# A change to a kernel

A Trainium2 kernel in raw Bass. Each change is traced through the code before it is run; then its result is given, and at the end why.

## The inputs

From the reference program:

~~~python
kernel_name = 'mk_vit_tower_d2_tok_img768_r4_bd6747'
~~~

The reference program's inputs, by name, type and shape:

~~~text
x: float32 [16, 3, 96, 96]
L0_tok_ln_gamma: float32 [3840]
L0_tok_ln_beta: float32 [3840]
L0_tok_W: float32 [192, 3840]
L0_tok_b: float32 [192]
L0_attn_Wqkv: float32 [576, 192]
L0_attn_Wproj: float32 [192, 192]
L0_attn_bproj: float32 [192]
L0_attn_s_q: float32 []
L0_attn_s_k: float32 []
L0_attn_s_v: float32 []
L0_attn_s_attn: float32 []
L0_attn_s_after: float32 []
L0_ffn_router_w: float32 [192, 8]
L0_ffn_router_b: float32 [8]
L0_ffn_w1: float32 [8, 192, 512]
L0_ffn_w2: float32 [8, 192, 512]
L0_ffn_w3: float32 [8, 512, 192]
L1_attn_ln1_w: float32 [192]
L1_attn_ln1_b: float32 [192]
L1_attn_ln2_w: float32 [192]
L1_attn_ln2_b: float32 [192]
L1_attn_in_proj_w: float32 [902, 192]
L1_attn_conv_w: float32 [512, 4]
L1_attn_conv_b: float32 [512]
L1_attn_dt_bias: float32 [6]
L1_attn_A_log: float32 [6]
L1_attn_D_skip: float32 [6]
L1_attn_ssm_norm_w: float32 [384]
L1_attn_out_proj_w: float32 [192, 384]
L1_attn_fc1_w: float32 [768, 192]
L1_attn_fc2_w: float32 [192, 384]
L1_ffn_router_w: float32 [8, 192]
L1_ffn_Wg: float32 [8, 768, 192]
L1_ffn_Wu: float32 [8, 768, 192]
L1_ffn_Wd: float32 [8, 192, 768]
~~~

## The kernel

This version passes the check below. Parts that the changes do not touch are left out, as marked.

~~~python
from contextlib import ExitStack
import numpy as np
import concourse.bass as bass
from concourse import mybir
ALU = mybir.AluOpType
ACT = mybir.ActivationFunctionType
F32 = mybir.dt.float32
BF16 = mybir.dt.bfloat16
I32 = mybir.dt.int32
U32 = mybir.dt.uint32
AX = mybir.AxisListType
P = 128
IMGS, CH, SIDE, PATCH = 16, 3, 96, 16
GRID = SIDE // PATCH
NTOK = GRID * GRID
T = IMGS * NTOK
TT = (T + P - 1) // P
TPAD = TT * P
LAST = T - (TT - 1) * P
D, DH, DM = 192, 96, 2
HB = IMGS // 2 * NTOK
WIN = GRID + 1
NWIN = IMGS * WIN * WIN
NCH = CH * 2 * 4
NALL = NCH + CH * 2
RING = 12
KTOK = PATCH * PATCH * CH * 5
PAIRS = IMGS // 2
HEADS, HD = 12, 16
HH = HEADS // 2
QLO, QHI, AHI = -4.0, 3.0, 7.0
MAGIC = 12582912.0
EPS = 1e-5
E = 8
SSH, SSD, SSN = 6, 64, 64
DI = SSH * SSD
DC = 4
HP = DI // P
SEG = NTOK + DC - 1
# ... lines 40 to 42 left out
WARM_START, WARM_SCORES, WARM_SORTED, WARM_NORM = 8, 12, (7, 7), 14
WEFF = (3, 6, 9, 12)
TILE_BANK = (4, 5, 6, 7, 1)
SUMS = 8
N_CONST = 38
W2 = 2 * HH * NTOK
SEGW = SSH * NTOK
def token_sums(eng, first, src, row, tot, step):
    w = src.rearrange("p y (r x) -> p (y r) x", x=WIN)
    step(eng.tensor_tensor(row.rearrange("p y r x -> p (y r) x"), w[:, :, 0:GRID], w[:, :, 1:WIN], ALU.add))
    r = row.rearrange("p y (b r) x -> p y b (r x)", r=WIN)
    t = tot[:, 0:T].rearrange("p (b n) -> p b n", n=NTOK)
    step(eng.tensor_tensor(t, r[:, 0, :, 0:NTOK], r[:, 0, :, GRID:GRID + NTOK], ALU.add))
    step(eng.tensor_tensor(t, t, r[:, 1, :, 0:NTOK], ALU.add))
    step(eng.tensor_tensor(t, t, r[:, 1, :, GRID:GRID + NTOK], ALU.add))
    for wy in range(2):
        for xh in range(2):
            half = slice(64 * xh, 64 * xh + 64)
            c = src[half, 1 - wy].rearrange("p (b r x) -> p b r x", r=WIN, x=WIN)
            c = c[:, :, wy:wy + GRID, 1 - xh:1 - xh + GRID]
            th = tot[half, 0:T].rearrange("p (b r x) -> p b r x", r=GRID, x=GRID)
            step(eng.tensor_tensor(th, th, c, ALU.add))
def build(nc, A, out):
    with ExitStack() as ctx:
        def sb(name, shape, dt=F32, scope=ctx):
            return scope.enter_context(nc.sbuf_tensor(name, shape, dt))
        ps = ctx.enter_context(nc.psum_tensor("ps", [P, 8, 512], F32))
        def row_of(b, n, parts=P):
            return ps[0:parts, b:b + n, :].rearrange("p b n -> p (b n)")
        def two_halves(b, parts=P):
            return ps[0:parts, b:b + 2, 0:HB]
        def scratch(name, rows, cols, dt):
            return nc.dram_tensor(name, (rows, cols), dt, kind="Internal").ap()
# ... lines 76 to 80 left out
        ones = sb("ones", [P, P])
        onesb = sb("onesb", [P, P], BF16)
        earlier = sb("earlier", [P, P], BF16)
# ... lines 84 to 89 left out
        inv_k = sb("inv_k", [P, 1])
        eps_t = sb("eps_t", [P, 1])
# ... lines 92 to 105 left out
        tok_b = sb("tok_b", [1, D])
# ... lines 107 to 120 left out
        arena = ExitStack()
        xp = sb("xp", [P, RING, TPAD], scope=arena)
# ... lines 123 to 127 left out
        xn = sb("xn", [P, TT, D])
        xt = sb("xt", [DH, DM, TPAD])
        xtp = sb("xtp", [DH, DM, IMGS, 64])
        st6 = sb("st6", [P, TT, 6])
        mv = sb("mv", [P, TT, 2])
        std = sb("std", [P, TT])
        rstd = sb("rstd", [P, TT])
# ... lines 135 to 161 left out
        arena = ExitStack()
        xw = sb("xw", [P, CH, 2, NWIN], scope=arena)
        xsq = sb("xsq", [P, CH, 2, NWIN], scope=arena)
        xsum = sb("xsum", [P, 2, NWIN], scope=arena)
        wall = sb("wall", [P, NALL, D], scope=arena)
        weff = sb("weff", [P, NCH, D], scope=arena)
        wug = sb("wug", [P, CH * 2, D], scope=arena)
        gam = sb("gam", [P, NALL], scope=arena)
        bet = sb("bet", [P, NALL], scope=arena)
        row = sb("row", [P, 2, 2, IMGS * WIN, GRID], scope=arena)
        tot = sb("tot", [P, 2, TPAD], scope=arena)
        acc = sb("acc", [P, 3, D], scope=arena)
        s12 = sb("s12", [P, 2, D], scope=arena)
        mom = sb("mom", [P, TT, 2], scope=arena)
        negmu = sb("negmu", [P, TT], scope=arena)
        pstd = sb("pstd", [P, TT], scope=arena)
        prstd = sb("prstd", [P, TT], scope=arena)
        var = sb("var", [P, TT], scope=arena)
        arena.close()
        arena = ExitStack()
# ... lines 182 to 198 left out
        arena = ExitStack()
# ... lines 200 to 209 left out
        arena = ExitStack()
        xn2 = sb("xn2", [P, TT, D], scope=arena)
# ... lines 212 to 229 left out
        x2 = xn2
        ft, sgf = yt, ysq
        S = {n: ctx.enter_context(nc.semaphore(n)) for n in """
            d_gam d_x0 d_x0b d_w0b d_wub d_x1 d_x2 d_w0 d_w1 d_w2 d_wu d_att d_ssm d_tx d_out
            d_xg0 d_xg1 d_xg2 d_xg3 d_xg4 d_w12a d_w12b d_w3a d_w3b d_ya d_yb d_yg d_yg2
            g_const g_pad g_sq a_beta g_wout g_hb g_ssm
            v_c v_rs v_top a_cv a_dtr a_ssr v_wug v_weff v_st v_acc v_h v_bn v_mv v_xn v_xt v_qe v_ki v_vi v_pre v_clip v_oi v_ot
            v_var v_lg v_oh v_te v_gt v_ht v_cv v_u v_one g_mix a_root v_id v_src v_inv v_la g_av v_gm v_mix v_dtx v_ys v_yz
            v_x2 v_fc v_cs
            a_sq a_xp a_s12 a_std a_xt a_qf a_vf a_at a_of a_ot a_ex a_gt a_sg a_y a_cp a_z a_xs a_dt
# ... lines 240 to 245 left out
        MOE = (dict(n=M1_TILES, hid=M1_H, k=1, w12=A["m1_w12"], w3=A["m1_w3"], before=0),
               dict(n=M2_TILES, hid=M2_H, k=2, w12=A["m2_w12"], w3=A["m2_w3"], before=M1_TILES))
        for r in MOE:
            q = r["n"] // 4
            r["groups"] = [(0, 1), (1, q), (q, 2 * q), (2 * q, 3 * q), (3 * q, 4 * q)]
            r["group_of"] = [i for i, (lo, hi) in enumerate(r["groups"]) for _ in range(lo, hi)]
        N_ATT, N_SSM, N_FIRST = 16 * 7, 16 * 13, 10
        block = ctx.enter_context(nc.Block())
        @block.sync
        def _(sp):
            def load(dst, src, s):
                sp.dma_start(dst, src).then_inc(S[s], 16)
            load(gam[:], A["gam"], "d_gam")
            load(bet[:], A["bet"], "d_gam")
# ... lines 260 to 278 left out
                def expert(j):
                    return sp.value_load(te[0:1, bass.ds(j, 1)], min_val=0, max_val=E - 1)
                def up_weights(e, b):
                    sp.dma_start(w12[b][:, :, 0:2 * hid],
                                 r["w12"][bass.ds(e, 1)].rearrange("e p m n -> (e p) m n")).then_inc(d_w12[b], 16)
                def down_weights(e, b):
                    sp.dma_start(w3[b][:, 0:hid // P, :],
                                 r["w3"][bass.ds(e, 1)].rearrange("e p c n -> (e p) c n")).then_inc(d_w3[b], 16)
# ... lines 287 to 318 left out
        def _(pool):
            g = nc.gpsimd
            made = [0]
            def const(ins):
                made[0] += 1
                ins.then_inc(S["g_const"], 1)
                pool.wait_ge(S["g_const"], made[0])
            const(g.memset(ones[:], 1.0))
            const(g.memset(inv_k[:], 1.0 / KTOK))
            const(g.memset(eps_t[:], EPS))
            const(g.memset(eps2_t[:], EPS * EPS))
            const(g.memset(magic_t[:], MAGIC))
            const(g.memset(neg_magic[:], -MAGIC))
            const(g.memset(tot[:, :, T:TPAD], 0.0))
            const(g.memset(xp[:, :, T:TPAD], 0.0))
            const(g.memset(busy[:], 0.0))
            const(g.affine_select(out=ident[:], in_=ones[:], compare_op=ALU.is_equal, fill=0.0, base=0,
                                  pattern=[[-1, P]], channel_multiplier=1))
            assert made[0] == N_FIRST
            g.memset(xt[:, :, T:TPAD], 0.0).then_inc(S["g_pad"], 1)
            g.memset(xtp[:, :, :, NTOK:64], 0.0).then_inc(S["g_pad"], 1)
            n_sq = [0]
            def step(ins):
                n_sq[0] += 1
                ins.then_inc(S["g_sq"], 1)
                pool.wait_ge(S["g_sq"], n_sq[0])
            pool.wait_ge(S["a_sq"], 2)
            step(g.tensor_tensor(xsq[:, 0], xsq[:, 0], xsq[:, 1], ALU.add))
            pool.wait_ge(S["a_sq"], 3)
            step(g.tensor_tensor(xsq[:, 0], xsq[:, 0], xsq[:, 2], ALU.add))
            token_sums(g, 0, xsq[:, 0], row[:, 1], tot[:, 1], step)
            assert n_sq[0] == SUMS + 2
            const(g.memset(onesb[:], 1.0))
            const(g.memset(ones8[:], 1.0))
# ... lines 353 to 376 left out
            def iota(out, pattern, base=0, channel_multiplier=0):
                const(g.iota(out, pattern=pattern, base=base, channel_multiplier=channel_multiplier,
                             allow_small_or_imprecise_dtypes=True))
# ... lines 380 to 442 left out
        def _(act):
            a = nc.scalar
            for c in range(CH):
                act.wait_ge(S[f"d_x{c}"], 16)
                for k in range(8):
# ... lines 448 to 460 left out
                    act.wait_ge(S["d_gam"], 32)
                    act.wait_ge(S["v_weff"], WEFF[n // 4 if n < 8 else c + 1] - 2)
                    a.activation(wall[:, n, :], wall[:, n, :], ACT.Copy, scale=bet[:, n:n + 1])\
                        .then_inc(S["a_beta"], 1)
            act.wait_ge(S["v_wug"], 2)
            for n in range(NCH, NALL):
                a.activation(wall[:, n, :], wall[:, n, :], ACT.Copy, scale=bet[:, n:n + 1])\
                    .then_inc(S["a_beta"], 1)
            act.wait_ge(S["v_var"], 1)
            a.activation(pstd[:], var[:], ACT.Sqrt, bias=eps_t[:]).then_inc(S["a_std"], 1)
            act.wait_ge(S["p_st"], 3)
            a.copy(s12[:].rearrange("p s d -> p (s d)"), ps[:, 3, 0:2 * D]).then_inc(S["a_s12"], 1)
            def deviations(i, twice=False):
                for t in range(TT):
                    act.wait_ge(S["v_mv"], TT * (i - 1) + t + 1)
                    a.activation(std[:, t:t + 1], mv[:, t, 1:2], ACT.Sqrt,
                                 bias=eps2_t[:] if twice else eps_t[:], scale=1.0 + EPS if twice else 1.0)\
                        .then_inc(S["a_std"], 1)
            def transposed(i, padded=False, ln=None):
                act.wait_ge(S["p_tr"], 2 * i - 1)
                act.wait_ge(S["g_pad"], 2)
                src = row_of(0, 2, DH)[:, 0:T]
                dst = xt[:, 0, 0:T]
                if padded:
                    src = src.rearrange("p (b n) -> p b n", n=NTOK)
                    dst = xtp[:, 0, :, 0:NTOK]
                if ln is None:
                    a.copy(dst, src).then_inc(S["a_xt"], 1)
                else:
                    act.wait_ge(S["d_ssm"], N_SSM)
                    a.activation(dst, src, ACT.Identity, bias=ln[:, 1, 0:1],
                                 scale=ln[:, 0, 0:1]).then_inc(S["a_xt"], 1)
            deviations(1)
            transposed(1, padded=True)
            act.wait_ge(S["v_cs"], 3)
            for r in range(4):
                if r == 2:
                    act.wait_ge(S["p_v"], 1)
                    a.activation(vf[:].rearrange("p (b j) d -> p b (j d)", j=2), ps[:, 0:4, 0:2 * D], ACT.Identity,
                                 bias=magic_t[:], scale=rsc[:, 2:3]).then_inc(S["a_vf"], 1)
                act.wait_ge(S["p_qk"], r + 1)
                a.activation(qf[:, r, :].rearrange("p (b n) -> p b n", b=2), two_halves(4 + 2 * (r % 2), DH),
# ... lines 503 to 519 left out
            def experts(m):
                r = MOE[m]
                n, half, before = r["n"], r["hid"] // 2, r["before"]
                deviations(2 if m == 0 else 5)
                transposed(2 if m == 0 else 5)
                act.wait_ge(S["v_lg"], m + 1)
                s = slice(0, E) if m == 0 else slice(0, 1)
                a.activation(ex8[:, :, s], below[:, :, s], ACT.Exp).then_inc(S["a_ex"], 1)
                def gathered(i):
                    lo, hi = r["groups"][i]
                    act.wait_ge(S["p_gt"], 10 * m + 2 * i + 1)
                    a.copy(xgt[:, 0, lo * P:hi * P], ps[0:DH, 6, 0:(hi - lo) * P]).then_inc(S["a_gt"], 1)
                def silu(j, s):
                    act.wait_ge(S["p_gu"], j * 2 + (s + 1 + 2 * before))
                    a.activation(sg[:, s, 0:half], ps[:, 2 * s, 0:half], ACT.Silu).then_inc(S["a_sg"], 1)
                def result(j, b, stored=None):
                    act.wait_ge(S["p_y"], j + (1 + before))
                    if stored is not None:
                        act.wait_ge(d_y[b], stored * 16 + 8 * before)
                    a.copy(ysb[m][:, b, :], ps[:, 4 + b, 0:D]).then_inc(S["a_y"], 1)
                gathered(0)
                silu(0, 0)
                silu(0, 1)
                gathered(1)
                for j in (1, 2):
                    silu(j, 0)
                    if j == 2:
                        gathered(3)
                    result(j - 1, 1 - j % 2)
                    silu(j, 1)
                    gathered(2 * j)
                with act.Fori(2, n // 2) as i:
                    for b in (1, 0):
                        j = i * 2 - b
                        silu(j, 0)
                        result(j - 1, 1 - b, i - 1)
                        silu(j, 1)
                silu(n - 1, 0)
                result(n - 2, 0, n // 2 - 1)
                silu(n - 1, 1)
                result(n - 1, 1, n // 2 - 1)
# ... lines 561 to 616 left out
        def _(dve):
            v = nc.vector
            chain = [0]
            def link(ins):
                chain[0] += 1
                ins.then_inc(S["v_c"], 1)
                dve.wait_ge(S["v_c"], chain[0])
            dve.wait_ge(S["d_gam"], 32)
            n_weff = [0]
            def chunks(c, lo, hi):
                k = slice(8 * c + lo, 8 * c + hi)
                v.tensor_tensor(weff[:, k, :], wall[:, k, :],
                                gam[:, k].unsqueeze(2).broadcast_to([P, hi - lo, D]), ALU.mult)\
                    .then_inc(S["v_weff"], 1)
                n_weff[0] += 1
                dve.wait_ge(S["v_weff"], n_weff[0])
                for xh in range(2):
                    half = slice(64 * xh, 64 * xh + 64)
                    centre = [n for n in (3 - xh, 5 - xh) if lo <= n < hi]
                    w = weff[half, 8 * c + centre[0]:8 * c + centre[-1] + 1:2, :]
                    u = 2 * c + (centre[0] - 3 + xh) // 2
                    v.tensor_tensor(w, w, wug[half, u:u + len(centre), :], ALU.add).then_inc(S["v_weff"], 1)
                    n_weff[0] += 1
            for first, last, arrived in ((0, 2, "d_wu"), (2, 2 * CH, "d_wub")):
# ... lines 641 to 651 left out
                dve.wait_ge(S[f"d_w{c}"], 16)
                chunks(c, 0, 8)
            assert n_weff[0] == WEFF[-1]
            n_st = [0]
            def step(ins):
                n_st[0] += 1
                ins.then_inc(S["v_st"], 1)
                dve.wait_ge(S["v_st"], n_st[0])
            for x in ("d_x0", "d_x0b", "d_x1", "d_x2"):
                dve.wait_ge(S[x], 16)
            dve.wait_ge(S["g_const"], N_FIRST)
            step(v.tensor_tensor(xsum[:], xw[:, 0], xw[:, 1], ALU.add))
            step(v.tensor_tensor(xsum[:], xsum[:], xw[:, 2], ALU.add))
            token_sums(v, 0, xsum[:], row[:, 0], tot[:, 0], step)
            assert n_st[0] == SUMS + 2
            dve.wait_ge(S["v_weff"], WEFF[-1])
            v.tensor_reduce(acc[:, 0, :], weff[:].rearrange("p c d -> p d c"), AX.X, ALU.add)\
                .then_inc(S["v_acc"], 1)
            for i, part in enumerate((slice(0, 16), slice(16, NALL))):
                dve.wait_ge(S["a_beta"], part.stop)
                v.tensor_reduce(acc[:, 1 + i, :], wall[:, part].rearrange("p c d -> p d c"), AX.X, ALU.add)\
                    .then_inc(S["v_acc"], 1)
            dve.wait_ge(S["v_acc"], 3)
            v.tensor_tensor(acc[:, 1, :], acc[:, 1, :], acc[:, 2, :], ALU.add).then_inc(S["v_acc"], 1)
            dve.wait_ge(S["v_acc"], 4)
            dve.wait_ge(S["d_att"], N_ATT)
            v.tensor_tensor(acc[0:1, 1, :], acc[0:1, 1, :], tok_b[:], ALU.add).then_inc(S["v_acc"], 1)
            dve.wait_ge(S["p_st"], 1)
            link(v.tensor_copy(mom[:].rearrange("p t s -> p (t s)"), ps[:, 2, 0:2 * TT]))
            link(v.tensor_scalar(negmu[:], mom[:, :, 0], -1.0, None, ALU.mult))
            link(v.tensor_tensor(var[:], negmu[:], negmu[:], ALU.mult))
            link(v.tensor_tensor(var[:], mom[:, :, 1], var[:], ALU.subtract))
            v.tensor_scalar(var[:], var[:], 0.0, None, ALU.max).then_inc(S["v_var"], 1)
            dve.wait_ge(S["a_std"], 1)
            link(v.reciprocal(prstd[:], pstd[:]))
            dve.wait_ge(S["a_s12"], 1)
            def embedded(t):
                dve.wait_ge(S["p_ht"], t + 1)
                link(v.scalar_tensor_tensor(out=h[:, t, :], in0=s12[:, 0, :], scalar=negmu[:, t:t + 1],
                                            in1=ps[:, TILE_BANK[t], 0:D], op0=ALU.mult, op1=ALU.add))
                v.scalar_tensor_tensor(out=h[:, t, :], in0=h[:, t, :], scalar=prstd[:, t:t + 1],
                                       in1=s12[:, 1, :], op0=ALU.mult, op1=ALU.add).then_inc(S["v_h"], 1)
            def statistics(i, t, src, between=None):
                v.bn_stats(st6[:, t, :], src[:, t, :]).then_inc(S["v_bn"], 1)
                if between is not None:
                    between()
                dve.wait_ge(S["v_bn"], TT * (i - 1) + t + 1)
                v.bn_aggr(mv[:, t, :], st6[:, t, :]).then_inc(S["v_mv"], 1)
            def layer_norm(i, tile, src, ready, base, stds, dst=xn):
                n_r = TT * (i - 1)
                def reciprocal(t):
                    dve.wait_ge(S["a_std"], stds + t + 1)
                    v.reciprocal(rstd[:, t:t + 1], std[:, t:t + 1]).then_inc(S["v_rs"], 1)
                def normalised(t):
                    dve.wait_ge(S["v_rs"], n_r + t + 1)
                    v.tensor_scalar(dst[:, t, :], src[:, t, :], mv[:, t, 0:1], rstd[:, t:t + 1],
                                    ALU.subtract, ALU.mult).then_inc(S["v_xn"], 1)
                for t in range(TT):
                    tile(t)
                    if t > 0:
                        reciprocal(t - 1)
                    dve.wait_ge(S[ready], base + t + 1)
                    statistics(i, t, src, None if t == 0 else lambda: normalised(t - 1))
                reciprocal(TT - 1)
                normalised(TT - 1)
            def transposed(i, padded=False, ln=None):
                dve.wait_ge(S["p_tr"], 2 * i)
                dve.wait_ge(S["g_pad"], 2)
                src = row_of(2, 2, DH)[:, 0:T]
                dst = xt[:, 1, 0:T]
                if padded:
                    src = src.rearrange("p (b n) -> p b n", n=NTOK)
                    dst = xtp[:, 1, :, 0:NTOK]
                if ln is None:
                    v.tensor_copy(dst, src).then_inc(S["v_xt"], 1)
                else:
                    dve.wait_ge(S["d_ssm"], N_SSM)
                    v.tensor_scalar(dst, src, ln[:, 0, 1:2], ln[:, 1, 1:2], ALU.mult, ALU.add)\
                        .then_inc(S["v_xt"], 1)
            layer_norm(1, embedded, h, "v_h", 0, 1)
            transposed(1, padded=True)
            v.reciprocal(rsc[:], scales[:]).then_inc(S["v_cs"], 1)
            link(v.tensor_tensor(c_sc[:, 2:3], scales[:, 0:1], scales[:, 1:2], ALU.mult))
            v.tensor_scalar(c_sc[:, 0:1], c_sc[:, 2:3], float(HD) ** -0.5 / NTOK, None, ALU.mult)\
# ... lines 736 to 751 left out
                v.tensor_scalar(vi[r, i], vc[r], QHI, None, ALU.min).then_inc(S["v_vi"], 1)
# ... lines 753 to 772 left out
                v.tensor_scalar(oi[:, j2], oc[:, j2], QHI, None, ALU.min).then_inc(S["v_oi"], 1)
# ... lines 774 to 778 left out
            def attended(t):
                dve.wait_ge(S["p_proj"], t + 1)
                v.scalar_tensor_tensor(out=h[:, t, :], in0=ps[:, TILE_BANK[t], 0:D], scalar=scales[:, 4:5],
                                       in1=hb[:, t, :], op0=ALU.mult, op1=ALU.add).then_inc(S["v_h"], 1)
            def experts(m, tile):
                r = MOE[m]
                n, half, before, K = r["n"], r["hid"] // 2, r["before"], r["k"]
                i_ln = 2 if m == 0 else 5
                layer_norm(i_ln, tile, h, "v_h", TT * (1 if m == 0 else 3),
                           TT + 1 if m == 0 else 4 * TT + 3)
                transposed(i_ln)
                dve.wait_ge(S["p_lg"], m + 1)
                lg = ps[:, 6, 0:TT * E].rearrange("p (t e) -> p t e", e=E)
# ... lines 792 to 866 left out
                def gathered(i):
                    lo, hi = r["groups"][i]
                    dve.wait_ge(S["p_gt"], 10 * m + 2 * i + 2)
                    v.tensor_copy(xgt[:, 1, lo * P:hi * P], ps[0:DH, 7, 0:(hi - lo) * P])\
                        .then_inc(S["v_gt"], 1)
                def product(j, s):
                    dve.wait_ge(S["a_sg"], j * 2 + (s + 1 + 2 * before))
                    v.tensor_tensor(ht[:, s, 0:half], sg[:, s, 0:half], ps[:, 2 * s + 1, 0:half], ALU.mult)\
                        .then_inc(S["v_ht"], 1)
# ... lines 876 to 888 left out
            def routed(t):
                rows = P if t < TT - 1 else LAST
                dve.wait_ge(S["d_yg"], 32)
                v.scalar_tensor_tensor(out=h[0:rows, t, :], in0=yg[0][0:rows, 0, t, :],
                                       scalar=gate[0:rows, 0, t:t + 1], in1=h[0:rows, t, :],
                                       op0=ALU.mult, op1=ALU.add).then_inc(S["v_h"], 1)
            experts(0, attended)
            layer_norm(3, routed, h, "v_h", 2 * TT, 2 * TT + 1, dst=xn2)
            dve.wait_ge(S["a_std"], 3 * TT + 2)
            link(v.reciprocal(rstd2[:], std2[:]))
            for t in range(TT):
                v.tensor_scalar(xn[:, t, :], h[:, t, :], mv[:, t, 0:1], rstd2[:, t:t + 1],
                                ALU.subtract, ALU.mult).then_inc(S["v_xn"], 1)
            transposed(3, padded=True, ln=ln1)
            v.tensor_scalar(nega[:, 2], alog[:], 88.7, None, ALU.min).then_inc(S["v_u"], 1)
            dve.wait_ge(S["p_dt"], 2)
            link(v.tensor_tensor(dtw[:, 0], ps[:, 4, 0:PAIRS * SSH].rearrange("p (j h) -> p j h", h=SSH),
# ... lines 906 to 966 left out
                dve.wait_ge(S["v_ys"], 2 * r + 2)
                dve.wait_ge(S["a_z"], r + 1)
                v.tensor_tensor(yt[:, r, 0:T], yt[:, r, 0:T], zs[:, r, :], ALU.mult).then_inc(S["v_yz"], 1)
            dve.wait_ge(S["a_std"], 3 * TT + 3)
            link(v.reciprocal(rstd2[:], std2[:]))
            def scanned(t):
                dve.wait_ge(S["p_out"], t + 1)
                v.scalar_tensor_tensor(out=x2[:, t, :], in0=ps[:, TILE_BANK[t], 0:D],
                                       scalar=rstd2[:, t:t + 1], in1=xn[:, t, :], op0=ALU.mult, op1=ALU.add)\
                    .then_inc(S["v_x2"], 1)
            layer_norm(4, scanned, x2, "v_x2", 0, 3 * TT + 3)
            transposed(4, ln=ln2)
            for r in range(HP):
                dve.wait_ge(S["a_fc"], r + 1)
# ... lines 981 to 984 left out
            def fed_forward(t):
                dve.wait_ge(S["p_f2"], t + 1)
                v.tensor_tensor(h[:, t, :], ps[:, TILE_BANK[t], 0:D], hb[:, t, :], ALU.add)\
                    .then_inc(S["v_h"], 1)
# ... lines 989 to 999 left out
        def _(pe):
            mm = nc.tensor.matmul
            def keep_busy(bank, n):
                for _ in range(n):
                    mm(ps[:, bank, :], busy[:, 0:P], busy[:], start=True, stop=True)
            pe.wait_ge(S["g_const"], N_FIRST)
            keep_busy(0, WARM_START)
            def chunk(n, t):
                return mm(ps[:, TILE_BANK[t], 0:D], xp[:, n % RING, t * P:t * P + P], weff[:, n, :],
                          start=(n == 0), stop=(n == NCH - 1))
            for n in range(NCH - 8):
                if n in (0, 4, 8):
                    pe.wait_ge(S["v_weff"], WEFF[n // 4])
                pe.wait_ge(S["a_xp"], n + 1)
                for t in range(TT):
                    ins = chunk(n, t)
                ins.then_inc(S["p_ch"], 1)
            pe.wait_ge(S["v_weff"], WEFF[-1])
            pe.wait_ge(S["a_xp"], NCH)
            for t in range(TT):
                for n in range(NCH - 8, NCH):
                    ins = chunk(n, t)
                ins.then_inc(S["p_ht"], 1)
                if t == 1:
                    pe.wait_ge(S["v_st"], SUMS + 2)
                    pe.wait_ge(S["g_sq"], SUMS + 2)
                    for u in range(TT):
                        for s in range(2):
                            ins = mm(ps[:, 2, 2 * u + s:2 * u + s + 1], tot[:, s, u * P:u * P + P], inv_k[:],
                                     start=True, stop=True)
                    ins.then_inc(S["p_st"], 1)
                    for s in range(2):
                        pe.wait_ge(S["v_acc"], 1 if s == 0 else 5)
                        mm(ps[:, 3, s * D:s * D + D], ones[:], acc[:, s, :], start=True, stop=True)\
                            .then_inc(S["p_st"], 1)
            def transposes(i, src, count):
                for t in range(TT):
                    pe.wait_ge(S["v_xn"], count + t + 1)
                    for m in range(DM):
                        ins = nc.tensor.transpose(row_of(2 * m, 2, DH)[:, t * P:t * P + P],
                                                  src[:, t, m * DH:m * DH + DH], ident[:])
                        if t == TT - 1:
                            ins.then_inc(S["p_tr"], 1)
                    keep_busy(TILE_BANK[t % 4], 2)
                pe.wait_ge(S["a_xt"], i)
                pe.wait_ge(S["v_xt"], i)
            def windows(m, b):
                return xtp[:, m, 8 * b:8 * b + 8, 0:NTOK]
            transposes(1, xn, 0)
            pe.wait_ge(S["d_att"], N_ATT)
            for r in range(4):
                if r == 2:
# ... lines 1052 to 1079 left out
            def attend(j):
                if j == 0:
                    pe.wait_ge(S["v_vi"], 2)
                pe.wait_ge(S["a_at"], j + 1)
                for i in range(2):
                    for hh in range(HEADS):
                        ins = mm(ps[64 * i:64 * i + 64, j // 2, (j % 2) * D + hh * HD:(j % 2) * D + (hh + 1) * HD],
                                 at[:, j % 2, hh * NTOK:hh * NTOK + 64], vi[:, i, j, hh * HD:(hh + 1) * HD],
                                 start=True, stop=True)
                ins.then_inc(S["p_av"], 1)
# ... lines 1090 to 1138 left out
                def gathered(i):
                    lo, hi = r["groups"][i]
                    lo1, hi1 = MOE[0]["groups"][i]
                    pe.wait_ge(S[f"d_xg{i}"], 16 * (hi - lo + m_ * (hi1 - lo1)))
                    if i >= 1:
                        pe.wait_ge(S["a_gt"], 5 * m_ + i)
                        pe.wait_ge(S["v_gt"], 5 * m_ + i)
                    for m in range(DM):
                        for c in range(hi - lo):
                            ins = nc.tensor.transpose(ps[0:DH, 6 + m, c * P:c * P + P],
                                                      xg[:, lo + c, m * DH:m * DH + DH], ident[:])
                        ins.then_inc(S["p_gt"], 1)
# ... lines 1151 to 1155 left out
                def up(j, b, s, wait=True):
                    if s == 0:
                        pe.wait_ge(d_w12[b], (j + (2 - b)) * 8 + 8 * before)
                    if wait:
                        pe.wait_ge(S["v_ht"], j * 2 + (s - 1 + 2 * before))
                    for g in range(2):
                        for c in range(tiles):
                            col = g * hid + (s * tiles + c) * P
                            for m in range(DM):
                                ins = mm(ps[:, 2 * s + g, c * P:c * P + P], w12[b][:, m, col:col + P],
                                         xgt[:, m, bass.ds(j * P, P)], start=(m == 0), stop=(m == 1))
                    ins.then_inc(S["p_gu"], 1)
                def down(j, b, s, wait=True):
                    pe.wait_ge(S["v_ht"], j * 2 + (s + 1 + 2 * before))
                    if s == 0:
                        pe.wait_ge(d_w3[b], (j + (2 - b)) * 8 + 8 * before)
                    if s == 0 and wait:
                        pe.wait_ge(S["a_y"], j + (before - 1))
                    for c in range(tiles):
                        ins = mm(ps[:, 4 + b, 0:D], ht[:, s, c * P:c * P + P], w3[b][:, s * tiles + c, :],
                                 start=(s == 0 and c == 0), stop=(s == 1 and c == tiles - 1))
                    if s == 1:
                        ins.then_inc(S["p_y"], 1)
# ... lines 1179 to 1249 left out
            def token_major(j):
                if j == 1:
                    pe.wait_ge(S["v_gm"], 1)
                if j >= 2:
                    pe.wait_ge(S["v_dtx"], j - 1)
                for r in range(HP):
                    ins = nc.tensor.transpose(ps[:, 6 + j % 2, r * P:r * P + P],
                                              xst[:, r, 2 * j:2 * j + 2, :].rearrange("p i n -> p (i n)"),
                                              ident[:])
                ins.then_inc(S["p_xs"], 1)
# ... lines 1260 to 1295 left out
                    ins = mm(ps[:, TILE_BANK[t], 0:D], yt[:, r, t * P:t * P + P], outproj[:, r, :],
                             start=(r == 0), stop=(r == HP - 1))
                ins.then_inc(S["p_out"], 1)
            pe.wait_ge(S["a_std"], 3 * TT + 3)
            transposes(4, xn, 4 * TT)
            for r in range(HP):
                if r == 2:
# ... lines 1303 to 1317 left out
def _halves(w):
    return w.reshape(DM, DH, -1).transpose(1, 0, 2)
def _chunks(w):
    return w.reshape(-1, P, w.shape[-1]).transpose(1, 0, 2)
def _patch_rows(w):
    n = w.shape[0]
    w = w.reshape(n, 2, 8, 2, 8, 5, CH)
    sh = np.stack([w[..., s, :] for s in (1, 3, 4, 2)])
    sh = sh.transpose(4, 3, 5, 6, 2, 0, 1)
    sh = sh.reshape(P, NCH, n)
    un = w[..., 0, :]
    un = un[:, ::-1, :, ::-1]
    un = un.transpose(3, 2, 4, 5, 1, 0).reshape(P, CH * 2, n)
    return sh, un
def _rows(w):
    return np.broadcast_to(w.reshape(1, -1), (P, w.size))
def kernel(**inputs):
# ... lines 1335 to 1341 left out
    for name, src in (("gam", "L0_tok_ln_gamma"), ("bet", "L0_tok_ln_beta")):
# ... lines 1343 to 1358 left out
    L = "L1_attn_"
# ... lines 1360 to 1373 left out
    for name, arr in a.items():
        arrays["in_" + name] = np.ascontiguousarray(arr)
        aps[name] = nc.dram_tensor("in_" + name, arr.shape, mybir.dt.from_np(arr.dtype),
                                   kind="ExternalInput").ap()
    out = nc.dram_tensor("out_h", (T, D), F32, kind="ExternalOutput").ap()
# ... lines 1379 to 1382 left out
~~~

## The check

Each version is built for the chip and then run in the instruction-level simulator with its race detector on. The run must end, and the outputs must be finite and agree with the reference within bounds. A version can fail by a data race, a semaphore race, a deadlock, NaN or inf, wrong values, a read of memory that it has not written, or a refusal by the build. The simulator fills memory that was never written with NaN and refuses most reads of bytes that still belong to an earlier tile.

## Change 1, to the kernel above

~~~diff
--- before.py
+++ after.py
@@ -44,13 +44,15 @@
 WEFF = (3, 6, 9, 12)
 TILE_BANK = (4, 5, 6, 7, 1)
 SUMS = 8
-N_CONST = 38
+DX = D + 2
+ORDER = (TT - 1,) + tuple(range(TT - 1))
+N_CONST = 42
 W2 = 2 * HH * NTOK
 SEGW = SSH * NTOK
-def token_sums(eng, first, src, row, tot, step):
+def token_sums(eng, src, row, tot, step):
     w = src.rearrange("p y (r x) -> p (y r) x", x=WIN)
-    step(eng.tensor_tensor(row.rearrange("p y r x -> p (y r) x"), w[:, :, 0:GRID], w[:, :, 1:WIN], ALU.add))
-    r = row.rearrange("p y (b r) x -> p y b (r x)", r=WIN)
+    step(eng.tensor_tensor(row[:].rearrange("p y r x -> p (y r) x"), w[:, :, 0:GRID], w[:, :, 1:WIN], ALU.add))
+    r = row[:].rearrange("p y (b r) x -> p y b (r x)", r=WIN)
     t = tot[:, 0:T].rearrange("p (b n) -> p b n", n=NTOK)
     step(eng.tensor_tensor(t, r[:, 0, :, 0:NTOK], r[:, 0, :, GRID:GRID + NTOK], ALU.add))
     step(eng.tensor_tensor(t, t, r[:, 1, :, 0:NTOK], ALU.add))
@@ -162,17 +164,18 @@
         arena = ExitStack()
         xw = sb("xw", [P, CH, 2, NWIN], scope=arena)
         xsq = sb("xsq", [P, CH, 2, NWIN], scope=arena)
-        xsum = sb("xsum", [P, 2, NWIN], scope=arena)
         wall = sb("wall", [P, NALL, D], scope=arena)
-        weff = sb("weff", [P, NCH, D], scope=arena)
+        weff = sb("weff", [P, NCH, DX], scope=arena)
         wug = sb("wug", [P, CH * 2, D], scope=arena)
         gam = sb("gam", [P, NALL], scope=arena)
         bet = sb("bet", [P, NALL], scope=arena)
-        row = sb("row", [P, 2, 2, IMGS * WIN, GRID], scope=arena)
-        tot = sb("tot", [P, 2, TPAD], scope=arena)
-        acc = sb("acc", [P, 3, D], scope=arena)
+        row = sb("row", [P, 2, IMGS * WIN, GRID], scope=arena)
+        tot = sb("tot", [P, TPAD], scope=arena)
+        acc = sb("acc", [P, 2, D], scope=arena)
+        s1row = sb("s1row", [P, D], scope=arena)
         s12 = sb("s12", [P, 2, D], scope=arena)
-        mom = sb("mom", [P, TT, 2], scope=arena)
+        mom = sb("mom", [P, TT], scope=arena)
+        nvar = sb("nvar", [P, TT], scope=arena)
         negmu = sb("negmu", [P, TT], scope=arena)
         pstd = sb("pstd", [P, TT], scope=arena)
         prstd = sb("prstd", [P, TT], scope=arena)
@@ -233,7 +236,7 @@
             d_gam d_x0 d_x0b d_w0b d_wub d_x1 d_x2 d_w0 d_w1 d_w2 d_wu d_att d_ssm d_tx d_out
             d_xg0 d_xg1 d_xg2 d_xg3 d_xg4 d_w12a d_w12b d_w3a d_w3b d_ya d_yb d_yg d_yg2
             g_const g_pad g_sq a_beta g_wout g_hb g_ssm
-            v_c v_rs v_top a_cv a_dtr a_ssr v_wug v_weff v_st v_acc v_h v_bn v_mv v_xn v_xt v_qe v_ki v_vi v_pre v_clip v_oi v_ot
+            v_c v_rp v_rs v_top a_s1 a_pstd a_cv a_dtr a_ssr v_wug v_weff v_acc v_h v_bn v_mv v_xn v_xt v_qe v_ki v_vi v_pre v_clip v_oi v_ot
             v_var v_lg v_oh v_te v_gt v_ht v_cv v_u v_one g_mix a_root v_id v_src v_inv v_la g_av v_gm v_mix v_dtx v_ys v_yz
             v_x2 v_fc v_cs
             a_sq a_xp a_s12 a_std a_xt a_qf a_vf a_at a_of a_ot a_ex a_gt a_sg a_y a_cp a_z a_xs a_dt
@@ -249,7 +252,7 @@
             q = r["n"] // 4
             r["groups"] = [(0, 1), (1, q), (q, 2 * q), (2 * q, 3 * q), (3 * q, 4 * q)]
             r["group_of"] = [i for i, (lo, hi) in enumerate(r["groups"]) for _ in range(lo, hi)]
-        N_ATT, N_SSM, N_FIRST = 16 * 7, 16 * 13, 10
+        N_ATT, N_SSM, N_FIRST = 16 * 7, 16 * 13, 14
         block = ctx.enter_context(nc.Block())
         @block.sync
         def _(sp):
@@ -329,8 +332,13 @@
             const(g.memset(eps2_t[:], EPS * EPS))
             const(g.memset(magic_t[:], MAGIC))
             const(g.memset(neg_magic[:], -MAGIC))
-            const(g.memset(tot[:, :, T:TPAD], 0.0))
+            const(g.memset(tot[:, T:TPAD], 0.0))
             const(g.memset(xp[:, :, T:TPAD], 0.0))
+            const(g.memset(xp[:, :, T:T + 1], 1.0))
+            const(g.memset(weff[:, :, D:D + 1], 1.0))
+            for xh in range(2):
+                twice = weff[64 * xh:64 * xh + 64].rearrange("p (c k) d -> p c k d", k=8)
+                const(g.memset(twice[:, :, 3 - xh:6 - xh:2, D:D + 1], 2.0))
             const(g.memset(busy[:], 0.0))
             const(g.affine_select(out=ident[:], in_=ones[:], compare_op=ALU.is_equal, fill=0.0, base=0,
                                   pattern=[[-1, P]], channel_multiplier=1))
@@ -346,7 +354,7 @@
             step(g.tensor_tensor(xsq[:, 0], xsq[:, 0], xsq[:, 1], ALU.add))
             pool.wait_ge(S["a_sq"], 3)
             step(g.tensor_tensor(xsq[:, 0], xsq[:, 0], xsq[:, 2], ALU.add))
-            token_sums(g, 0, xsq[:, 0], row[:, 1], tot[:, 1], step)
+            token_sums(g, xsq[:, 0], row, tot, step)
             assert n_sq[0] == SUMS + 2
             const(g.memset(onesb[:], 1.0))
             const(g.memset(ones8[:], 1.0))
@@ -466,10 +474,16 @@
             for n in range(NCH, NALL):
                 a.activation(wall[:, n, :], wall[:, n, :], ACT.Copy, scale=bet[:, n:n + 1])\
                     .then_inc(S["a_beta"], 1)
-            act.wait_ge(S["v_var"], 1)
-            a.activation(pstd[:], var[:], ACT.Sqrt, bias=eps_t[:]).then_inc(S["a_std"], 1)
+            act.wait_ge(S["p_ht"], 1)
+            a.copy(s1row[LAST:LAST + 1, :], ps[LAST:LAST + 1, TILE_BANK[TT - 1], 0:D]).then_inc(S["a_s1"], 1)
             act.wait_ge(S["p_st"], 3)
             a.copy(s12[:].rearrange("p s d -> p (s d)"), ps[:, 3, 0:2 * D]).then_inc(S["a_s12"], 1)
+            for i, t in enumerate(ORDER):
+                act.wait_ge(S["v_var"], i + 1)
+                a.activation(pstd[:, t:t + 1], nvar[:, t:t + 1], ACT.Sqrt, bias=eps_t[:], scale=-1.0)\
+                    .then_inc(S["a_pstd"], 1)
+                act.wait_ge(S["v_mv"], i + 1)
+                a.activation(std[:, t:t + 1], mv[:, t, 1:2], ACT.Sqrt, bias=eps_t[:]).then_inc(S["a_std"], 1)
             def deviations(i, twice=False):
                 for t in range(TT):
                     act.wait_ge(S["v_mv"], TT * (i - 1) + t + 1)
@@ -490,7 +504,6 @@
                     act.wait_ge(S["d_ssm"], N_SSM)
                     a.activation(dst, src, ACT.Identity, bias=ln[:, 1, 0:1],
                                  scale=ln[:, 0, 0:1]).then_inc(S["a_xt"], 1)
-            deviations(1)
             transposed(1, padded=True)
             act.wait_ge(S["v_cs"], 3)
             for r in range(4):
@@ -625,7 +638,7 @@
             n_weff = [0]
             def chunks(c, lo, hi):
                 k = slice(8 * c + lo, 8 * c + hi)
-                v.tensor_tensor(weff[:, k, :], wall[:, k, :],
+                v.tensor_tensor(weff[:, k, 0:D], wall[:, k, :],
                                 gam[:, k].unsqueeze(2).broadcast_to([P, hi - lo, D]), ALU.mult)\
                     .then_inc(S["v_weff"], 1)
                 n_weff[0] += 1
@@ -633,7 +646,7 @@
                 for xh in range(2):
                     half = slice(64 * xh, 64 * xh + 64)
                     centre = [n for n in (3 - xh, 5 - xh) if lo <= n < hi]
-                    w = weff[half, 8 * c + centre[0]:8 * c + centre[-1] + 1:2, :]
+                    w = weff[half, 8 * c + centre[0]:8 * c + centre[-1] + 1:2, 0:D]
                     u = 2 * c + (centre[0] - 3 + xh) // 2
                     v.tensor_tensor(w, w, wug[half, u:u + len(centre), :], ALU.add).then_inc(S["v_weff"], 1)
                     n_weff[0] += 1
@@ -652,45 +665,43 @@
                 dve.wait_ge(S[f"d_w{c}"], 16)
                 chunks(c, 0, 8)
             assert n_weff[0] == WEFF[-1]
-            n_st = [0]
-            def step(ins):
-                n_st[0] += 1
-                ins.then_inc(S["v_st"], 1)
-                dve.wait_ge(S["v_st"], n_st[0])
-            for x in ("d_x0", "d_x0b", "d_x1", "d_x2"):
-                dve.wait_ge(S[x], 16)
-            dve.wait_ge(S["g_const"], N_FIRST)
-            step(v.tensor_tensor(xsum[:], xw[:, 0], xw[:, 1], ALU.add))
-            step(v.tensor_tensor(xsum[:], xsum[:], xw[:, 2], ALU.add))
-            token_sums(v, 0, xsum[:], row[:, 0], tot[:, 0], step)
-            assert n_st[0] == SUMS + 2
-            dve.wait_ge(S["v_weff"], WEFF[-1])
-            v.tensor_reduce(acc[:, 0, :], weff[:].rearrange("p c d -> p d c"), AX.X, ALU.add)\
-                .then_inc(S["v_acc"], 1)
             for i, part in enumerate((slice(0, 16), slice(16, NALL))):
                 dve.wait_ge(S["a_beta"], part.stop)
-                v.tensor_reduce(acc[:, 1 + i, :], wall[:, part].rearrange("p c d -> p d c"), AX.X, ALU.add)\
+                v.tensor_reduce(acc[:, i, :], wall[:, part].rearrange("p c d -> p d c"), AX.X, ALU.add)\
                     .then_inc(S["v_acc"], 1)
+            dve.wait_ge(S["v_acc"], 2)
+            v.tensor_tensor(acc[:, 0, :], acc[:, 0, :], acc[:, 1, :], ALU.add).then_inc(S["v_acc"], 1)
             dve.wait_ge(S["v_acc"], 3)
-            v.tensor_tensor(acc[:, 1, :], acc[:, 1, :], acc[:, 2, :], ALU.add).then_inc(S["v_acc"], 1)
-            dve.wait_ge(S["v_acc"], 4)
             dve.wait_ge(S["d_att"], N_ATT)
-            v.tensor_tensor(acc[0:1, 1, :], acc[0:1, 1, :], tok_b[:], ALU.add).then_inc(S["v_acc"], 1)
+            v.tensor_tensor(acc[0:1, 0, :], acc[0:1, 0, :], tok_b[:], ALU.add).then_inc(S["v_acc"], 1)
             dve.wait_ge(S["p_st"], 1)
-            link(v.tensor_copy(mom[:].rearrange("p t s -> p (t s)"), ps[:, 2, 0:2 * TT]))
-            link(v.tensor_scalar(negmu[:], mom[:, :, 0], -1.0, None, ALU.mult))
-            link(v.tensor_tensor(var[:], negmu[:], negmu[:], ALU.mult))
-            link(v.tensor_tensor(var[:], mom[:, :, 1], var[:], ALU.subtract))
-            v.tensor_scalar(var[:], var[:], 0.0, None, ALU.max).then_inc(S["v_var"], 1)
-            dve.wait_ge(S["a_std"], 1)
-            link(v.reciprocal(prstd[:], pstd[:]))
-            dve.wait_ge(S["a_s12"], 1)
-            def embedded(t):
-                dve.wait_ge(S["p_ht"], t + 1)
+            link(v.tensor_copy(mom[:], ps[:, 2, 0:TT]))
+            def moments(i, t):
+                dve.wait_ge(S["p_ht"], i + 1)
+                link(v.tensor_scalar(negmu[:, t:t + 1], ps[:, TILE_BANK[t], D:D + 1], -1.0 / KTOK, None, ALU.mult))
+                link(v.scalar_tensor_tensor(out=var[:, t:t + 1], in0=negmu[:, t:t + 1], scalar=negmu[:, t:t + 1],
+                                            in1=mom[:, t:t + 1], op0=ALU.mult, op1=ALU.subtract))
+                v.tensor_scalar(nvar[:, t:t + 1], var[:, t:t + 1], 0.0, None, ALU.min).then_inc(S["v_var"], 1)
+            def embedded(i, t):
+                dve.wait_ge(S["a_pstd"], i + 1)
+                v.reciprocal(prstd[:, t:t + 1], pstd[:, t:t + 1]).then_inc(S["v_rp"], 1)
+                if i == 0:
+                    dve.wait_ge(S["a_s12"], 1)
                 link(v.scalar_tensor_tensor(out=h[:, t, :], in0=s12[:, 0, :], scalar=negmu[:, t:t + 1],
                                             in1=ps[:, TILE_BANK[t], 0:D], op0=ALU.mult, op1=ALU.add))
+                dve.wait_ge(S["v_rp"], i + 1)
                 v.scalar_tensor_tensor(out=h[:, t, :], in0=h[:, t, :], scalar=prstd[:, t:t + 1],
                                        in1=s12[:, 1, :], op0=ALU.mult, op1=ALU.add).then_inc(S["v_h"], 1)
+                dve.wait_ge(S["v_h"], i + 1)
+                v.bn_stats(st6[:, t, :], h[:, t, :]).then_inc(S["v_bn"], 1)
+                dve.wait_ge(S["v_bn"], i + 1)
+                v.bn_aggr(mv[:, t, :], st6[:, t, :]).then_inc(S["v_mv"], 1)
+            def normalised_first(i, t):
+                dve.wait_ge(S["a_std"], i + 1)
+                v.reciprocal(rstd[:, t:t + 1], std[:, t:t + 1]).then_inc(S["v_rs"], 1)
+                dve.wait_ge(S["v_rs"], i + 1)
+                v.tensor_scalar(xn[:, t, :], h[:, t, :], mv[:, t, 0:1], rstd[:, t:t + 1],
+                                ALU.subtract, ALU.mult).then_inc(S["v_xn"], 1)
             def statistics(i, t, src, between=None):
                 v.bn_stats(st6[:, t, :], src[:, t, :]).then_inc(S["v_bn"], 1)
                 if between is not None:
@@ -728,7 +739,12 @@
                     dve.wait_ge(S["d_ssm"], N_SSM)
                     v.tensor_scalar(dst, src, ln[:, 0, 1:2], ln[:, 1, 1:2], ALU.mult, ALU.add)\
                         .then_inc(S["v_xt"], 1)
-            layer_norm(1, embedded, h, "v_h", 0, 1)
+            for i, t in enumerate(ORDER):
+                moments(i, t)
+                if i > 0:
+                    normalised_first(i - 1, ORDER[i - 1])
+                embedded(i, t)
+            normalised_first(TT - 1, ORDER[-1])
             transposed(1, padded=True)
             v.reciprocal(rsc[:], scales[:]).then_inc(S["v_cs"], 1)
             link(v.tensor_tensor(c_sc[:, 2:3], scales[:, 0:1], scales[:, 1:2], ALU.mult))
@@ -785,7 +801,7 @@
                 n, half, before, K = r["n"], r["hid"] // 2, r["before"], r["k"]
                 i_ln = 2 if m == 0 else 5
                 layer_norm(i_ln, tile, h, "v_h", TT * (1 if m == 0 else 3),
-                           TT + 1 if m == 0 else 4 * TT + 3)
+                           TT if m == 0 else 4 * TT + 2)
                 transposed(i_ln)
                 dve.wait_ge(S["p_lg"], m + 1)
                 lg = ps[:, 6, 0:TT * E].rearrange("p (t e) -> p t e", e=E)
@@ -893,8 +909,8 @@
                                        scalar=gate[0:rows, 0, t:t + 1], in1=h[0:rows, t, :],
                                        op0=ALU.mult, op1=ALU.add).then_inc(S["v_h"], 1)
             experts(0, attended)
-            layer_norm(3, routed, h, "v_h", 2 * TT, 2 * TT + 1, dst=xn2)
-            dve.wait_ge(S["a_std"], 3 * TT + 2)
+            layer_norm(3, routed, h, "v_h", 2 * TT, 2 * TT, dst=xn2)
+            dve.wait_ge(S["a_std"], 3 * TT + 1)
             link(v.reciprocal(rstd2[:], std2[:]))
             for t in range(TT):
                 v.tensor_scalar(xn[:, t, :], h[:, t, :], mv[:, t, 0:1], rstd2[:, t:t + 1],
@@ -967,14 +983,14 @@
                 dve.wait_ge(S["v_ys"], 2 * r + 2)
                 dve.wait_ge(S["a_z"], r + 1)
                 v.tensor_tensor(yt[:, r, 0:T], yt[:, r, 0:T], zs[:, r, :], ALU.mult).then_inc(S["v_yz"], 1)
-            dve.wait_ge(S["a_std"], 3 * TT + 3)
+            dve.wait_ge(S["a_std"], 3 * TT + 2)
             link(v.reciprocal(rstd2[:], std2[:]))
             def scanned(t):
                 dve.wait_ge(S["p_out"], t + 1)
                 v.scalar_tensor_tensor(out=x2[:, t, :], in0=ps[:, TILE_BANK[t], 0:D],
                                        scalar=rstd2[:, t:t + 1], in1=xn[:, t, :], op0=ALU.mult, op1=ALU.add)\
                     .then_inc(S["v_x2"], 1)
-            layer_norm(4, scanned, x2, "v_x2", 0, 3 * TT + 3)
+            layer_norm(4, scanned, x2, "v_x2", 0, 3 * TT + 2)
             transposed(4, ln=ln2)
             for r in range(HP):
                 dve.wait_ge(S["a_fc"], r + 1)
@@ -1005,7 +1021,7 @@
             pe.wait_ge(S["g_const"], N_FIRST)
             keep_busy(0, WARM_START)
             def chunk(n, t):
-                return mm(ps[:, TILE_BANK[t], 0:D], xp[:, n % RING, t * P:t * P + P], weff[:, n, :],
+                return mm(ps[:, TILE_BANK[t], 0:D + 1], xp[:, n % RING, t * P:t * P + P], weff[:, n, 0:D + 1],
                           start=(n == 0), stop=(n == NCH - 1))
             for n in range(NCH - 8):
                 if n in (0, 4, 8):
@@ -1016,36 +1032,41 @@
                 ins.then_inc(S["p_ch"], 1)
             pe.wait_ge(S["v_weff"], WEFF[-1])
             pe.wait_ge(S["a_xp"], NCH)
-            for t in range(TT):
+            for i, t in enumerate(ORDER):
                 for n in range(NCH - 8, NCH):
                     ins = chunk(n, t)
                 ins.then_inc(S["p_ht"], 1)
-                if t == 1:
-                    pe.wait_ge(S["v_st"], SUMS + 2)
+                if i == 0:
                     pe.wait_ge(S["g_sq"], SUMS + 2)
                     for u in range(TT):
-                        for s in range(2):
-                            ins = mm(ps[:, 2, 2 * u + s:2 * u + s + 1], tot[:, s, u * P:u * P + P], inv_k[:],
-                                     start=True, stop=True)
+                        ins = mm(ps[:, 2, u:u + 1], tot[:, u * P:u * P + P], inv_k[:], start=True, stop=True)
                     ins.then_inc(S["p_st"], 1)
-                    for s in range(2):
-                        pe.wait_ge(S["v_acc"], 1 if s == 0 else 5)
-                        mm(ps[:, 3, s * D:s * D + D], ones[:], acc[:, s, :], start=True, stop=True)\
-                            .then_inc(S["p_st"], 1)
-            def transposes(i, src, count):
-                for t in range(TT):
-                    pe.wait_ge(S["v_xn"], count + t + 1)
+                if i == 1:
+                    pe.wait_ge(S["a_s1"], 1)
+                    mm(ps[:, 3, 0:D], ones[LAST:LAST + 1, :], s1row[LAST:LAST + 1, :], start=True, stop=True)\
+                        .then_inc(S["p_st"], 1)
+                    pe.wait_ge(S["v_acc"], 4)
+                    mm(ps[:, 3, D:2 * D], ones[:], acc[:, 0, :], start=True, stop=True)\
+                        .then_inc(S["p_st"], 1)
+            def transposes(i, src, count, order=tuple(range(TT))):
+                for at_, t in enumerate(order):
+                    pe.wait_ge(S["v_xn"], count + at_ + 1)
                     for m in range(DM):
                         ins = nc.tensor.transpose(row_of(2 * m, 2, DH)[:, t * P:t * P + P],
                                                   src[:, t, m * DH:m * DH + DH], ident[:])
-                        if t == TT - 1:
+                        if t == order[-1]:
                             ins.then_inc(S["p_tr"], 1)
-                    keep_busy(TILE_BANK[t % 4], 2)
+                    if order[0] == 0:
+                        keep_busy(TILE_BANK[t % 4], 2)
+                    elif t == order[2]:
+                        keep_busy(TILE_BANK[order[1]], 2)
+                    elif t == order[3]:
+                        keep_busy(TILE_BANK[order[2]], 3)
                 pe.wait_ge(S["a_xt"], i)
                 pe.wait_ge(S["v_xt"], i)
             def windows(m, b):
                 return xtp[:, m, 8 * b:8 * b + 8, 0:NTOK]
-            transposes(1, xn, 0)
+            transposes(1, xn, 0, ORDER)
             pe.wait_ge(S["d_att"], N_ATT)
             for r in range(4):
                 if r == 2:
@@ -1296,7 +1317,7 @@
                     ins = mm(ps[:, TILE_BANK[t], 0:D], yt[:, r, t * P:t * P + P], outproj[:, r, :],
                              start=(r == 0), stop=(r == HP - 1))
                 ins.then_inc(S["p_out"], 1)
-            pe.wait_ge(S["a_std"], 3 * TT + 3)
+            pe.wait_ge(S["a_std"], 3 * TT + 2)
             transposes(4, xn, 4 * TT)
             for r in range(HP):
                 if r == 2:
~~~

### Trace

1. Hunks in order.
- Constants: `DX = 194`, `ORDER = (4,0,1,2,3)`, `N_CONST` 38 to 42; `token_sums` loses an argument.
- Arena: `xsum` removed, `weff` widened, `row`, `tot`, `acc`, `mom` cut, `s1row` and `nvar` added.
- Semaphores: `v_st` out; `v_rp`, `a_s1`, `a_pstd` in; `N_FIRST` 14.
- Pool: four more constant memsets; the sums use `row`, `tot`.
- ScalarE: copy of row `LAST` from bank 1, an ordered `pstd`/`std` loop, `deviations(1)` removed.
- VectorE: token sums and `weff` reduce removed, `moments`, `embedded`, `normalised_first` per tile, `a_std` bases lowered by one.
- TensorE: 193-column chunks, tile 4 first, one moment column per tile, `transposes` with an order.

2. Dimensions. T = 16*36 = 576, TT = 5, TPAD = 640, LAST = 64. Tile 4 uses bank 1, tiles 0 to 3 use banks 4 to 7. A chunk output is 193 fp32 = 772 bytes, inside one 2 KiB bank.

3. Do the memset counts match? ones, inv_k, eps_t, eps2_t, magic_t, neg_magic, tot, xp make 8; xp ones, weff ones and two `twice` fills make 12; busy 13, ident 14. `N_FIRST` = 14, and 38 + 4 = 42. Each `const` waits for itself, so the 1.0 at column T lands after the zero fill and 2.0 after 1.0.

4. Does column D of `weff` give the token sum? `twice` for xh = 0 takes k = 3:6:2 = 3,5; for xh = 1, 2:5:2 = 2,4. `centre` is (3-xh, 5-xh), the same chunks that receive `wug`. The total weight is 128*24 + 128*6 = 3840 = KTOK, so `-1.0 / KTOK` gives minus the mean.

5. Does row 64 of tile 4 give the column sums? `xp[:, :, T:T + 1]` is 1.0, so that output row is the sum over all 24 chunks and 128 partitions of `weff`, what the removed reduce plus ones-matmul computed. The ring revisits slots at n = 12. The fill of `xp` itself is partly omitted, but pads were already memset once and had to survive reuse in this scheme. The matmul from `ones[64:65]` and `s1row[64:65]` has K = 1 at base partition 64, a legal row start, and spreads that row to 128 outputs.

6. Can pad row 64 produce NaN? Its `negmu` is -1, its `mom` is 0, so var = 1, `min` with 0 gives 0, and the root is of 0 + EPS. Its h is near s1 - s1, scaled by about 316, finite. Real rows give mu^2 - E[x^2], at most 0 after the min; `scale=-1.0` restores the sign.

7. Are the new writes to `weff` column D racing VectorE's writes? VectorE now writes `0:D` only, so bytes are disjoint. TensorE reads after `g_const >= 14` and `v_weff`.

8. VectorE lost `g_const`, `d_x*` and `v_weff` waits. It no longer touches `xw`, `xsum`, `tot` or `row`. Before its later work it takes `p_st >= 1`, which TensorE posts after `g_const >= 14` and `a_xp >= 24`. ScalarE's first visible use of `eps_t` here follows `p_ht >= 1`, behind the same TensorE wait. Both chains are transitive and complete.

9. Counts of `v_acc`: two reduces give 2, the add 3, the `tok_b` add 4; TensorE waits 4. `p_st`: 1 after the five moment columns, 2 after the s1 broadcast, 3 after the beta sum; ScalarE waits 3.

10. Could these waits cycle? TensorE at i = 0 posts `p_ht` 1 and needs `g_sq >= 10` from Pool, which depends on ScalarE squares. At i = 1 it needs `a_s1`, which ScalarE posts after `p_ht >= 1`, and `v_acc >= 4`, which VectorE reaches before any wait on `p_st`. ScalarE then posts `a_s12`. First trip: VectorE posts `v_var` 1, ScalarE `a_pstd` 1, VectorE `v_mv` 1, ScalarE `a_std` 1. Middle trip i = 2, tile 1: `v_var` 3 precedes `normalised_first(1, 0)` with `a_std >= 2`, then `a_pstd >= 3`. Last: `a_std >= 5` needs `v_mv` 5, already posted. No cycle.

11. Same-engine hazards. `negmu` and `var` writes are linked before use; `prstd` waits `v_rp`, h waits `link` then `v_h`, `st6` waits `v_bn`, `rstd` waits `v_rs`. `mv` is read after `a_std >= i+1`, and ScalarE waited on `v_mv`. The Trainium skill's warning on stale [P,1] scalars is therefore met by each wait.

12. `a_std` totals: before 1 + 5 = 6 after the first norm, now 5. Layer 2 base 5, layer 3 base 10, `std2` 16 = 3TT+1, the next 17 = 3TT+2, layer 4 base 17, layer 5 base 22 = 4TT+2. All printed waits match. Waits inside omitted parts are not visible. `v_rs`, `v_bn`, `v_mv`, `v_xn`, `v_h` each still total 5.

13. Does the new transpose order overwrite unread PSUM? t = 4 writes flat columns 512 to 639, bank 1 and bank 3, columns 0 to 127. `v_xn >= 1` implies tile 4 was embedded, after `a_s12`; TensorE itself took `a_s1`. t = 0 writes banks 0 and 2; bank 2's moments were copied under a link before. `keep_busy` runs at t = 1 on bank 4 (tile 0 is finished by `v_xn >= 3`) and at t = 2 on bank 5 (tile 1, `v_xn >= 4`). `order[-1]` = 3 gives `p_tr` 1 then 2, as the readers expect.

14. Bank 1 has two readers: ScalarE's `s1row` copy after `p_ht >= 1`, VectorE's `moments(0, 4)` after `p_ht >= 1` and `p_st >= 1`. Both touch quadrant 2. No semaphore orders one against the other. By the Trainium skill's PSUM page, even read against read in one bank and quadrant collides on the chip if simultaneous. In time, the copy starts at `p_ht` 1, while VectorE must also await five further fp32 matmuls, `p_st`, and a linked copy of `mom`; the short ScalarE copy should be over unless ScalarE is behind. ScalarE's last beta scaling precedes VectorE's second reduce, so it is not behind. Neither read alters data, so a byte-level race needs more than this; a strict bank check is the exposure.

15. Overlays. `xsum` alone frees 6272 bytes, `row` 5376, `tot` 2560; additions are under 1 KiB, so space shrinks. Offsets inside the arena shift against later arenas, whose bodies are partly omitted; printed late readers (`s12`, `negmu`, `prstd`) end before `v_xn` 5.

16. Weighing. No fault is certain on printed lines. The riskiest new access is the `s1row` read of bank 1 beside VectorE's read; `p_ht >= 1` orders both after the write, `pe.wait_ge(S["a_s1"], 1)` protects it from the later overwrite, and `p_st` spaces the reads in time. Second are unseen overlays and unseen `a_std` waits. The forecast is a pass, with a bank-conflict report as the likeliest failure.

Verdict before the run: it passes the check (chance of passing: 80 in 100).

### Result

The version failed with a data race.

~~~text
PsumBankConflict: PSUM bank conflict (core 0): DVE READ(ps) and the earlier Activation READ(ps) both use PSUM bank 1, partitions 64-95, and nothing orders them: the earlier instruction is Activation instruction #58 and engine DVE is only synchronized with Activation instructions through #57.
Prior Instruction I-796 : ACT TensorCopy wait:S[p_ht]>=1 out=[dt.float32@s1row_set+12288:[[192, 1], [1, 192]]] in=[dt.float32@ps_set+262656:[[4096, 1], [1, 192]]]  update:S[a_s1]++1
Current Instruction I-1198 : DVE TensorScalarPtr wait:S[p_ht]>=1 out=[dt.float32@negmu_set+4:[[5, 128], [1, 1]]] in=[dt.float32@ps_set+704:[[4096, 128], [1, 1]], -0.00026041666666666666] op0=AluOpType.mult reverse0=False op1=AluOpType.bypass reverse1=False apply_transpose=False is_tensor_scalar_addr=False is_scalar_tensor_tensor=False is_tensor_tensor_scan=False negate_second_output=False  update:S[v_c]++1
~~~

## Trying a fix

Step 14 names this fault. DVE's `TensorScalarPtr` at `ps_set+704`, 512 + 192, is `moments(0, 4)` reading bank 1; Activation #58, posting `a_s1`, is the `s1row` copy. DVE's synchronization reaches only #57. The first `moments` needs `a_s1 >= 1`.

~~~diff
--- before.py
+++ after.py
@@ -679,4 +679,6 @@
             def moments(i, t):
                 dve.wait_ge(S["p_ht"], i + 1)
+                if i == 0:
+                    dve.wait_ge(S["a_s1"], 1)
                 link(v.tensor_scalar(negmu[:, t:t + 1], ps[:, TILE_BANK[t], D:D + 1], -1.0 / KTOK, None, ALU.mult))
                 link(v.scalar_tensor_tensor(out=var[:, t:t + 1], in0=negmu[:, t:t + 1], scalar=negmu[:, t:t + 1],
~~~

The wait puts every VectorE read of bank 1 after the ScalarE copy completes. ScalarE posts `a_s1` after `p_ht >= 1` and beta scalings that need only earlier VectorE work, so no cycle arises; the count stays 1. Later tiles use banks 4 to 7, which ScalarE does not read in this phase. A hidden fault in omitted overlays or `a_std` waits remains possible, but printed counts agree, so a pass is likelier. Chance of passing: 86 in 100.

The patched version passed the check.

The run confirms that one added wait removes the reported conflict and that the check finds no second fault; the patched version was not run on a chip. The patch cures the fault: `a_s1` is posted by the copy itself. It gives up only the possible overlap of that copy with the first `moments` read. `embedded(0, 4)` reads bank 1 after `a_pstd >= 1`, which ScalarE posts behind the copy, so it needs no further wait. The beta scalings need more than the earlier VectorE work that the try names: the printed ones also stand behind `d_gam`, a DMA count. Part of the ScalarE code before the copy is left out, so for those lines the absence of a cycle rests on the run.

## Why change 1 failed

The deciding rule is in the message and on the Trainium skill's PSUM page: accesses by different engines must be kept apart per bank and quadrant, reads against reads included. Before the change no printed ScalarE line read bank 1 at this point; `s12` came wholly from bank 3. A chip could be harmed, since that page measures overlapping ScalarE and VectorE reads raising `PSUM_COLLISION` and mostly returning wrong data.

On a chip. Whether this short copy would overlap was not tried.

The trace in hindsight. Step 14 found the exact pair and wrote "No semaphore orders one against the other", then set that aside because "the short ScalarE copy should be over" and "a byte-level race needs more than this". It let elapsed time stand in for an ordering edge and took two reads as a lesser case. An unordered pair in one bank and quadrant is the fault here whatever the timing, and the page that the step cited has two readers collide too, if simultaneous.

Step 16 repeated this: "`p_st` spaces the reads in time" is no order, and "No fault is certain on printed lines" was false. The wait list was enough to show it: VectorE waits `a_beta`, `v_acc`, `d_att`, `p_st` and `p_ht` before the read, and none of these follows the copy. The counts in steps 9 and 12 hold, and the patched version passed with no other change.

To carry over. When a change adds an access to a PSUM bank and quadrant that another engine also reads or writes, look for a semaphore chain from one access's completion to the other. A shared wait on the producing matmul, or a likely gap in time, orders nothing between two reads.
